# A change to a kernel

A Trainium2 kernel in Tile for eight cores. Each change is traced through the code before it is run; then its result is given, and at the end why.

## The inputs

From the reference program:

~~~python
kernel_name = 'mk_prb_d1_jaxref_r8_a4b6ab'
~~~

The reference program's inputs, by name, type and shape, before any split over the cores:

~~~text
L0_attn_hidden_states: bfloat16 [4, 256, 256]
L0_attn_w_qkv: bfloat16 [256, 8192]
L0_attn_w_z: bfloat16 [256, 4096]
L0_attn_w_b: bfloat16 [256, 32]
L0_attn_w_a: bfloat16 [256, 32]
L0_attn_w_out: bfloat16 [4096, 256]
L0_attn_conv_w: bfloat16 [8192, 4]
L0_attn_dt_bias: bfloat16 [32]
L0_attn_A_log: bfloat16 [32]
L0_attn_norm_weight: bfloat16 [128]
L0_ffn_router_w: bfloat16 [256, 8]
L0_ffn_w1: bfloat16 [8, 256, 1024]
L0_ffn_w2: bfloat16 [8, 512, 256]
L0_ffn_w_gate: bfloat16 [256, 1024]
L0_ffn_w_up: bfloat16 [256, 1024]
L0_ffn_w_down: bfloat16 [1024, 256]
~~~

## The kernel

This version passes the check below.

~~~python
import numpy as np
import ml_dtypes
import concourse.bass as bass
import concourse.tile as tile
from concourse import mybir
from concourse.kernels.custom_comms import mesh
A = mybir.AluOpType
AF = mybir.ActivationFunctionType
BF = mybir.dt.bfloat16
F32 = mybir.dt.float32
CORES = ("core_a", "core_b", "hbm")
def input_shard_spec():
    return {
        "L0_attn_w_z": (None, CORES),
        "L0_attn_w_b": (None, CORES),
        "L0_attn_w_a": (None, CORES),
        "L0_attn_w_out": (CORES, None),
        "L0_attn_dt_bias": (CORES,),
        "L0_attn_A_log": (CORES,),
        "L0_ffn_w1": (CORES, None, None),
        "L0_ffn_w2": (CORES, None, None),
        "L0_ffn_w_gate": (None, CORES),
        "L0_ffn_w_up": (None, CORES),
        "L0_ffn_w_down": (CORES, None),
    }
def bc(ap, axis, n):
    shape = list(ap.shape)
    shape[axis] = n
    return ap.broadcast_to(shape)
def _consts():
    p = np.arange(128)[:, None]
    f = np.arange(128)[None, :]
    ident = (p == f).astype(np.float32)
    sl = (p > f).astype(np.float32)
    u = (p <= f).astype(np.float32)
    neg = np.where(f < p, -30000.0, 0.0)
    nstr = np.where(f > p, -1.0, 0.0)
    c = np.arange(64)[None, :]
    q = p % 64
    ic = (q == c).astype(np.float32)
    bdn = np.where((c > q) & (c // 32 == q // 32), -1.0, 0.0)
    return np.concatenate([ident, sl, u, np.tile(neg, (1, 4)), nstr, ic, bdn], axis=1).astype(ml_dtypes.bfloat16)
def kernel(tc: tile.TileContext, ins: dict, outs: list) -> None:
    nc = tc.nc
    V, S, P, T = nc.vector, nc.scalar, nc.gpsimd, nc.tensor
    out = outs[0]
    g = lambda n: ins["L0_" + n]
    x_in = g("attn_hidden_states")
    groups = [list(range(8))]
    cdram = nc.inline_tensor(_consts(), name="cmasks")
    low_np = (np.arange(8)[None, :] < np.arange(8)[:, None]).astype(ml_dtypes.bfloat16)
    lowdram = nc.inline_tensor(np.ascontiguousarray(low_np), name="lowmask")
    with tc.sbuf_pool(name="sb", bufs=1) as sb, tc.sbuf_pool(name="wk", bufs=2) as wk, \
            tc.psum_pool(name="pa", bufs=2) as pap, tc.psum_pool(name="pg", bufs=4) as pgp, \
            tc.psum_pool(name="pf", bufs=2) as pfp:
        def pa(dtype=F32):
            return pap.tile([128, 512 if dtype == F32 else 1024], dtype, name="pa", tag="pa")
        def pg(dtype=F32):
            return pgp.tile([128, 512 if dtype == F32 else 1024], dtype, name="pg", tag="pg")
        def pf(dtype=F32):
            return pfp.tile([128, 512 if dtype == F32 else 1024], dtype, name="pf", tag="pf")
        turn = [0]
        def evx():
            turn[0] += 1
            return "AADAD"[turn[0] % 5] == "A"
        def evac(e, out, in_):
            (S.copy if e else V.tensor_copy)(out=out, in_=in_)
        act_groups = [[]]
        def grouped(**kw):
            ins_ = S.activation(**kw).ins
            if len(act_groups) > 1:
                for e in act_groups[-2]:
                    tc.add_manual_dep(ins_, e.name, mybir.DependencyInfo(mybir.DependencyClass.NoSync, mybir.DependencyReason.DATA), reason="table order")
            act_groups[-1].append(ins_)
        def expln(**kw):
            grouped(**kw)
        def silu(out, in_):
            grouped(out=out, in_=in_, func=AF.Silu)
        def evacn(e, out, in_):
            if e:
                S.activation(out=out, in_=in_, func=AF.Copy, scale=-1.0)
            else:
                V.tensor_scalar(out=out, in0=in_, scalar1=-1.0, scalar2=None, op0=A.mult)
        kt = lambda ap: ap.rearrange("(k p) c -> p k c", p=128)
        xs = sb.tile([128, 8, 256], BF, name="xs", tag="xs")
        xv = x_in[:, :, :].rearrange("b (h p) d -> p (b h) d", p=128)
        nc.sync.dma_start(out=xs[:, 0:4, :], in_=xv[:, 0:4, :])
        nc.scalar.dma_start(out=xs[:, 4:8, :], in_=xv[:, 4:8, :])
        cm = sb.tile([128, 3 * 128 + 512 + 256], BF, name="cm")
        nc.scalar.dma_start(out=cm[:], in_=cdram[:, :])
        ident, SL, U = cm[:, 0:128], cm[:, 128:256], cm[:, 256:384]
        NEG4, NSTR, IC, BDN = cm[:, 384:896], cm[:, 896:1024], cm[:, 1024:1088], cm[:, 1088:1152]
        wsm = sb.tile([128, 2, 17], BF, name="wsm")
        dtA = sb.tile([128, 2, 4], BF, name="dtA")
        P.dma_start(out=dtA[:, 0, :], in_=bc(g("attn_dt_bias")[:].rearrange("(o c) -> o c", o=1), 0, 128))
        P.dma_start(out=dtA[:, 1, :], in_=bc(g("attn_A_log")[:].rearrange("(o c) -> o c", o=1), 0, 128))
        nc.sync.dma_start(out=wsm[:, :, 9:13], in_=kt(g("attn_w_a")[:, :]))
        nc.sync.dma_start(out=wsm[:, :, 13:17], in_=kt(g("attn_w_b")[:, :]))
        pid = nc.sync.partition_id()
        wqkv, cwd = g("attn_w_qkv"), g("attn_conv_w")
        wqk = sb.tile([128, 2, 2, 256], BF, name="wqk")
        wv_ = sb.tile([128, 2, 512], BF, name="wv_")
        cw = sb.tile([128, 8, 4], BF, name="cw")
        for q in range(2):
            nc.sync.dma_start(out=wqk[:, :, q, :], in_=kt(wqkv[:, bass.ds(pid * 256 + 2048 * q, 256)]))
        for q in range(2):
            nc.sync.dma_start(out=cw[:, 2 * q:2 * q + 2, :], in_=cwd[bass.ds(pid * 256 + 2048 * q, 256), :].rearrange("(t p) j -> p t j", p=128))
        nc.sync.dma_start(out=wsm[:, :, 0:8], in_=kt(g("ffn_router_w")[:, :]))
        nc.sync.dma_start(out=wsm[:, :, 8:9], in_=kt(g("ffn_router_w")[:, bass.ds(pid, 1)]))
        lowm = sb.tile([128, 8], BF, name="lowm")
        nc.sync.dma_start(out=lowm[:], in_=bc(lowdram[bass.ds(pid, 1), :], 0, 128))
        nc.sync.dma_start(out=wv_[:], in_=kt(wqkv[:, bass.ds(pid * 512 + 4096, 512)]))
        nc.sync.dma_start(out=cw[:, 4:8, :], in_=cwd[bass.ds(pid * 512 + 4096, 512), :].rearrange("(t p) j -> p t j", p=128))
        wz = sb.tile([128, 2, 512], BF, name="wz")
        nc.sync.dma_start(out=wz[:], in_=kt(g("attn_w_z")[:, :]))
        w1 = sb.tile([128, 2, 1024], BF, name="w1")
        nc.sync.dma_start(out=w1[:], in_=g("ffn_w1")[0, :, :].rearrange("(k p) c -> p k c", p=128))
        wga, wup = sb.tile([128, 2, 128], BF, name="wga"), sb.tile([128, 2, 128], BF, name="wup")
        nc.sync.dma_start(out=wga[:], in_=kt(g("ffn_w_gate")[:, :]))
        nc.sync.dma_start(out=wup[:], in_=kt(g("ffn_w_up")[:, :]))
        w2 = sb.tile([128, 4, 256], BF, name="w2")
        nc.sync.dma_start(out=w2[:], in_=g("ffn_w2")[0, :, :].rearrange("(k p) c -> p k c", p=128))
        wdn = sb.tile([128, 256], BF, name="wdn")
        nc.sync.dma_start(out=wdn[:], in_=g("ffn_w_down")[:, :])
        wo = sb.tile([128, 4, 256], BF, name="wo")
        nc.sync.dma_start(out=wo[:], in_=kt(g("attn_w_out")[:, :]))
        nw = sb.tile([128, 1], BF, name="nw")
        nc.sync.dma_start(out=nw[:], in_=g("attn_norm_weight")[:].rearrange("(p o) -> p o", o=1))
        xo = sb.tile([128, 2, 128], BF, name="xo")
        nc.sync.dma_start(out=xo[:], in_=x_in[:, :, :].rearrange("(b e) s d -> b s e d", e=2)[bass.ds(pid // 4, 1), bass.ds(((pid // 2) % 2) * 128, 128), :, bass.ds((pid % 2) * 128, 128)].rearrange("b p e d -> (b p) e d"))
        S.preload_act_table_set("natural_log_exp_and_others")
        ones = sb.tile([128, 128], BF, name="ones")
        V.memset(ones[:], 1.0)
        mhalf = sb.tile([128, 16], F32, name="mhalf")
        V.memset(mhalf[:], -0.5)
        phalf = sb.tile([128, 16], F32, name="phalf")
        V.memset(phalf[:], 0.5)
        mx = sb.tile([128, 8, 4, 260], BF, name="mx")
        V.memset(mx[:, :, :, 0:4], 0.0)
        TTF = [sb.tile([128, 4, 4, 128], BF, name=f"TTF{c}") for c in range(2)]
        warm = pa()
        for _ in range(12):
            T.matmul(warm[:].rearrange("p (h i) -> p h i", h=4), lhsT=ones[:], rhs=bc(ones[:].unsqueeze(1), 1, 4), start=True, stop=True)
        st = sb.tile([128, 8, 6], F32, name="st")
        mv = sb.tile([128, 8, 2], F32, name="mv")
        rstd = sb.tile([128, 8], F32, name="rstd")
        nmr = sb.tile([128, 8], F32, name="nmr")
        epsc = sb.tile([128, 1], F32, name="epsc")
        V.memset(epsc[:], 1e-5)
        xn = sb.tile([128, 8, 256], BF, name="xn", tag="xn")
        xrT = sb.tile([128, 2, 1024], BF, name="xrT", tag="xrT")
        xnT = sb.tile([128, 2, 1024], BF, name="xnT")
        for hf in range(2):
            for k in range(2):
                pt = pg(BF)
                for t in range(4):
                    T.transpose(pt[:, t * 128:(t + 1) * 128], xs[:, hf * 4 + t, k * 128:(k + 1) * 128], ident)
                S.copy(out=xrT[:, k, hf * 512:(hf + 1) * 512], in_=pt[:, 0:512])
        for hf in range(2):
            hs = slice(4 * hf, 4 * hf + 4)
            for t in range(4 * hf, 4 * hf + 4):
                V.bn_stats(out=st[:, t, :], in_=xs[:, t, :])
                V.bn_aggr(out=mv[:, t, :], in_=st[:, t, :])
            expln(out=rstd[:, hs], in_=mv[:, hs, 1], func=AF.Ln, bias=epsc[:])
            expln(out=rstd[:, hs], in_=rstd[:, hs], func=AF.Exp, scale=-0.5)
            V.scalar_tensor_tensor(out=nmr[:, hs], in0=mv[:, hs, 0], scalar=-1.0, in1=rstd[:, hs], op0=A.mult, op1=A.mult)
            for t in range(4 * hf, 4 * hf + 4):
                V.tensor_scalar(out=xn[:, t, :], in0=xs[:, t, :], scalar1=rstd[:, t:t + 1], scalar2=nmr[:, t:t + 1], op0=A.mult, op1=A.add)
            for k in range(2):
                pt = pg(BF)
                for t in range(4):
                    T.transpose(pt[:, t * 128:(t + 1) * 128], xn[:, hf * 4 + t, k * 128:(k + 1) * 128], ident)
                evac(k, xnT[:, k, hf * 512:(hf + 1) * 512], pt[:, 0:512])
        ps = pa()
        for t in range(8):
            for k in range(2):
                T.matmul(ps[:, t * 17:(t + 1) * 17], lhsT=xrT[:, k, t * 128:(t + 1) * 128], rhs=wsm[:, k, :], start=(k == 0), stop=(k == 1))
        cs_ps = pa()
        for k in range(2):
            T.matmul(cs_ps[:, 0:17], lhsT=ones[:], rhs=wsm[:, k, :], start=(k == 0), stop=(k == 1))
        cs = sb.tile([128, 17], F32, name="cs")
        V.tensor_copy(out=cs[:], in_=cs_ps[:, 0:17])
        pj = sb.tile([128, 8, 17], F32, name="pj")
        pj2 = sb.tile([128, 8, 17], F32, name="pj2")
        b8 = lambda ap, n: bc(ap.unsqueeze(2), 2, n)
        V.tensor_tensor(out=pj[:], in0=ps[:, 0:136].rearrange("p (t c) -> p t c", c=17), in1=b8(rstd[:], 17), op=A.mult)
        V.tensor_tensor(out=pj2[:], in0=b8(nmr[:], 17), in1=bc(cs[:].unsqueeze(1), 1, 8), op=A.mult)
        V.tensor_tensor(out=pj[:], in0=pj[:], in1=pj2[:], op=A.add)
        def proj(ct, mk=pf, flip=0):
            w = lambda k: wqk[:, k, ct // 2, (ct % 2) * 128:(ct % 2) * 128 + 128] if ct < 4 else wv_[:, k, (ct - 4) * 128:(ct - 3) * 128]
            for hf in range(2):
                pp = mk()
                for k in range(2):
                    T.matmul(pp[:], lhsT=w(k), rhs=xnT[:, k, hf * 512:(hf + 1) * 512], start=(k == 0), stop=(k == 1))
                evac((hf + flip) % 2, mx[:, ct, 2 * hf:2 * hf + 2, 4:260], pp[:].rearrange("p (b t) -> p b t", b=2))
        for c in range(2):
            P.memset(TTF[c][64:128, :, :, 0:64], 0.0)
        dg = sb.tile([128, 8, 4, 64], BF, name="dg", tag="dg")
        for c in range(8):
            P.tensor_tensor(out=dg[:, c, :, :], in0=bc(IC.unsqueeze(1), 1, 4), in1=bc(cw[:, c, :].unsqueeze(2), 2, 64), op=A.mult)
        for ct in (0, 2, 1, 3):
            proj(ct)
        ab = sb.tile([128, 2, 8, 4], F32, name="ab")
        aa = sb.tile([128, 8, 4], F32, name="aa")
        gg = sb.tile([128, 8, 4], F32, name="gg")
        g16 = sb.tile([128, 8, 4], BF, name="g16")
        beta = sb.tile([128, 8, 4], F32, name="beta")
        lnb = sb.tile([128, 8, 4], F32, name="lnb")
        eA = sb.tile([128, 4], F32, name="eA")
        h8 = lambda ap: bc(ap.unsqueeze(1), 1, 8)
        expln(out=eA[:], in_=dtA[:, 1, :], func=AF.Exp)
        V.tensor_tensor(out=aa[:], in0=pj[:, :, 9:13], in1=h8(dtA[:, 0, :]), op=A.add)
        V.scalar_tensor_tensor(out=ab[:, 0], in0=aa[:], scalar=-1.0, in1=aa[:], op0=A.mult, op1=A.max)
        V.tensor_scalar(out=ab[:, 1], in0=pj[:, :, 13:17], scalar1=-80.0, scalar2=None, op0=A.max)
        expln(out=ab[:], in_=ab[:], func=AF.Exp, scale=-1.0)
        V.tensor_scalar(out=beta[:], in0=ab[:, 1], scalar1=1.0, scalar2=None, op0=A.add)
        expln(out=ab[:], in_=ab[:], func=AF.Ln, bias=1.0)
        V.scalar_tensor_tensor(out=gg[:], in0=aa[:], scalar=0.0, in1=ab[:, 0], op0=A.max, op1=A.add)
        V.scalar_tensor_tensor(out=gg[:], in0=gg[:], scalar=-1.0, in1=h8(eA[:]), op0=A.mult, op1=A.mult)
        V.tensor_scalar(out=lnb[:], in0=ab[:, 1], scalar1=-1.0, scalar2=None, op0=A.mult)
        V.tensor_copy(out=g16[:], in_=gg[:])
        V.reciprocal(out=beta[:], in_=beta[:])
        E = sb.tile([128, 8, 4, 128], BF, name="E")
        NA = sb.tile([128, 8, 4, 128], BF, name="NA")
        E21 = sb.tile([128, 4, 2, 4, 128], BF, name="E21")
        LO, HI = slice(0, 64), slice(64, 128)
        hv2 = (LO, HI)
        EB = sb.tile([128, 2, 4, 4, 64], BF, name="EB")
        gUc = [sb.tile([128, 4, 4, 128], BF, name="gU0", tag="sq"), sb.tile([128, 4, 4, 128], BF, name="gU1")]
        gU = lambda t: gUc[t % 2][:, t // 2]
        def decay(t):
            sg = pa()
            T.matmul(sg[:], lhsT=ident, rhs=NEG4, start=True, stop=False)
            T.matmul(sg[:], lhsT=SL, rhs=gU(t).rearrange("p h i -> p (h i)"), start=False, stop=True)
            expln(out=E[:, t], in_=sg[:].rearrange("p (h i) -> p h i", h=4), func=AF.Exp)
        def bscale(t):
            for h in range(4):
                V.tensor_scalar(out=E[:, t, h, :], in0=E[:, t, h, :], scalar1=beta[:, t, h:h + 1], scalar2=None, op0=A.mult)
            for hv in hv2:
                P.tensor_tensor(out=EB[hv, t % 2, t // 2], in0=E[hv, t, :, hv], in1=bc(BDN[hv, :].unsqueeze(1), 1, 4), op=A.mult)
        def decay21(b):
            sg = pa()
            T.matmul(sg[:].rearrange("p (h i) -> p h i", h=4), lhsT=SL, rhs=bc(g16[:, 2 * b, :].unsqueeze(2), 2, 128), start=True, stop=False)
            T.matmul(sg[:], lhsT=ones[:], rhs=gU(2 * b + 1).rearrange("p h i -> p (h i)"), start=False, stop=True)
            expln(out=E21[:, b, 0], in_=sg[:].rearrange("p (h i) -> p h i", h=4), func=AF.Exp)
        for t in (0, 4, 2, 6):
            for h in range(4):
                V.tensor_scalar(out=gU(t)[:, h, :], in0=U, scalar1=gg[:, t, h:h + 1], scalar2=None, op0=A.mult)
            decay(t)
        for t in (0, 4, 2, 6):
            bscale(t)
        for t in (1, 5, 3, 7):
            P.tensor_tensor(out=gU(t), in0=bc(U.unsqueeze(1), 1, 4), in1=bc(g16[:, t, :].unsqueeze(2), 2, 128), op=A.mult)
        for t in (1, 5, 3, 7):
            decay(t)
            decay21(t // 2)
        rw = sb.tile([128, 8], BF, name="rw")
        m8 = sb.tile([128, 8, 8], F32, name="m8")
        for t in range(8):
            V.max(out=m8[:, t, :], in_=pj[:, t, 0:8])
        d2 = sb.tile([128, 8, 2], F32, name="d2")
        V.tensor_tensor(out=d2[:, :, 0], in0=m8[:, :, 1], in1=m8[:, :, 0], op=A.subtract)
        V.tensor_tensor(out=d2[:, :, 1], in0=pj[:, :, 8], in1=m8[:, :, 0], op=A.subtract)
        expln(out=d2[:], in_=d2[:], func=AF.Exp)
        for t in (1, 5, 3, 7):
            bscale(t)
        act_groups.append([])
        KQ = sb.tile([128, 2, 2, 2, 512], BF, name="KQ", tag="KQ")
        sq = sb.tile([128, 2, 2, 2, 512], BF, name="sq", tag="sq")
        def conv_kq(kh, kq):
                ct = (1 - kq) * 2 + kh
                pc = [pg(), pg()]
                for j in range(4):
                    for a in range(2):
                        for th in range(2):
                            T.matmul(pc[a][hv2[th], :].rearrange("p (b t) -> p b t", b=2), lhsT=dg[hv2[a], ct, j, :], rhs=mx[hv2[a], ct, 2 * th:2 * th + 2, 1 + j:257 + j], start=(j == 0), stop=(j == 3), tile_position=(64 * a, 64 * th))
                for a in range(2):
                    silu(out=KQ[:, kh, kq, a, :], in_=pc[a][:])
                V.tensor_tensor(out=sq[:, kh, kq], in0=KQ[:, kh, kq], in1=KQ[:, kh, kq], op=A.mult)
        with tc.high_priority(offset=120):
            for kh in range(2):
                for kq in range(2):
                    conv_kq(kh, kq)
        pss = [pg(), pg()]
        for kh in range(2):
            for kq in range(2):
                for bl in range(2):
                    for c in range(2):
                        col = ((bl * 2 + c) * 2 + kh) * 2 + kq
                        o = bl * 256 + c * 128
                        for a in range(2):
                            for th in range(2):
                                T.matmul(pss[th][:, col:col + 1], lhsT=sq[hv2[th], kh, kq, a, o:o + 128], rhs=ones[hv2[th], 0:1], start=(a == 0), stop=(a == 1), tile_position=(64 * th, 0))
        ssq = sb.tile([128, 4, 2, 2, 2], F32, name="ssq")
        for th in range(2):
            V.tensor_scalar(out=ssq[:, 2 * th:2 * th + 2].rearrange("p b c k q -> p (b c k q)"), in0=pss[th][:, 0:16], scalar1=1e-6, scalar2=None, op0=A.add)
        rk2 = sb.tile([128, 4, 2, 2], F32, name="rk2")
        V.reciprocal(out=rk2[:], in_=ssq[:, :, :, :, 0])
        rki = sb.tile([128, 4, 2, 2], F32, name="rki")
        P.tensor_tensor(out=rki[:], in0=ssq[:, :, :, :, 0], in1=phalf[:].rearrange("p (b c k) -> p b c k", b=4, c=2), op=A.pow)
        rqc = sb.tile([128, 4, 2, 2], F32, name="rqc")
        G1 = sb.tile([128, 4, 2, 2, 256], BF, name="G1")
        G2 = sb.tile([128, 4, 2, 2, 128], BF, name="G2")
        XTA = [sb.tile([128, 4, 2, 2, 64], BF, name=f"XTA{c}") for c in range(2)]
        def gscale(e, out, in_, sc):
            if e:
                S.activation(out=out, in_=in_, func=AF.Copy, scale=sc)
            else:
                V.tensor_scalar(out=out, in0=in_, scalar1=sc, scalar2=None, op0=A.mult)
        def gram(bl, c):
            n = 256 if c == 0 else 128
            G = G1 if c == 0 else G2
            o = bl * 256 + c * 128
            for kh in range(2):
                pp = [pg(), pg()]
                pv = [p_[:, 0:2 * n].rearrange("p (q t) -> p q t", q=2) for p_ in pp]
                for a in range(2):
                    for th in range(2):
                        T.matmul(pv[th], lhsT=KQ[hv2[th], kh, 0, a, o:o + 128], rhs=KQ[hv2[th], kh, :, a, o:o + n], start=(a == 0), stop=(a == 1), tile_position=(64 * th, 0))
                for th in range(2):
                    b = 2 * th + bl
                    gscale((kh + th) % 2, G[:, b, kh], pv[th], rk2[:, b, c, kh:kh + 1])
            for b in (bl, bl + 2):
                t = 2 * b + c
                for hv in hv2:
                    V.tensor_tensor(out=XTA[c][hv, b], in0=bc(G[hv, b, :, 0:1, hv], 2, 2), in1=EB[hv, c, b].rearrange("p (s m) j -> p s m j", s=2), op=A.mult)
        km = lambda ap: ap.rearrange("p (k m) i -> p k m i", k=2)
        def np_(t):
            b, c = t // 2, t % 2
            for q, dst in ((0, NA), (1, E)):
                src = G1[:, b, :, q, 0:128] if c == 0 else G2[:, b, :, q, :]
                P.tensor_tensor(out=km(dst[:, t]), in0=bc(src.unsqueeze(2), 2, 2), in1=km(E[:, t]), op=A.mult)
        def np21(b):
            for h in range(4):
                V.tensor_scalar(out=E21[:, b, 0, h, :], in0=E21[:, b, 0, h, :], scalar1=beta[:, 2 * b, h:h + 1], scalar2=None, op0=A.mult)
            for q in (1, 0):
                P.tensor_tensor(out=km(E21[:, b, q]), in0=bc(G1[:, b, :, q:q + 1, 128:256], 2, 2), in1=km(E21[:, b, 0]), op=A.mult)
        for bl in range(2):
            gram(bl, 0)
        vv = sb.tile([128, 8, 4, 128], BF, name="vv")
        vs = vv
        zs = sb.tile([128, 8, 512], BF, name="zs")
        act = sb.tile([128, 5, 1024], BF, name="act")
        xnR = sb.tile([128, 2, 1024], BF, name="xnR")
        def vconv(b):
            pc = [pf(), pf()]
            for c in range(2):
                for h in range(4):
                    o = (c * 4 + h) * 64
                    for j in range(4):
                        for a in range(2):
                            T.matmul(pc[a][:, o:o + 64], lhsT=mx[hv2[a], 4 + h, b, c * 128 + 1 + j:c * 128 + 129 + j], rhs=dg[hv2[a], 4 + h, j, :], start=(j == 0), stop=(j == 3), tile_position=(64 * a, 0))
            for a in range(2):
                silu(out=vv[:, 2 * b:2 * b + 2, :, 64 * a:64 * a + 64], in_=pc[a][:].rearrange("p (c h x) -> p c h x", c=2, h=4))
            for t in (2 * b, 2 * b + 1):
                for kh in range(2):
                    V.tensor_scalar(out=vs[:, t, 2 * kh:2 * kh + 2, :], in0=vv[:, t, 2 * kh:2 * kh + 2, :], scalar1=rki[:, t // 2, t % 2, kh:kh + 1], scalar2=None, op0=A.mult)
        def zproj(t):
            pz = pf()
            for k in range(2):
                T.matmul(pz[:], lhsT=xnT[:, k, t * 128:(t + 1) * 128], rhs=wz[:, k, :], start=(k == 0), stop=(k == 1))
            silu(out=zs[:, t, :], in_=pz[:])
        def glu(i, hf, mk):
            tk = slice(hf * 512, hf * 512 + 512)
            pgt = mk()
            for k in range(2):
                lw = w1[:, k, i * 128:(i + 1) * 128] if i < 4 else wga[:, k, :]
                T.matmul(pgt[:], lhsT=lw, rhs=xnT[:, k, tk], start=(k == 0), stop=(k == 1))
            sgl = wk.tile([128, 512], BF, name="sgl", tag="sgl")
            silu(out=sgl[:], in_=pgt[:])
            pu = mk()
            for k in range(2):
                lw = w1[:, k, 512 + i * 128:512 + (i + 1) * 128] if i < 4 else wup[:, k, :]
                T.matmul(pu[:], lhsT=lw, rhs=(xnR if i < 4 else xnT)[:, k, tk], start=(k == 0), stop=(k == 1))
            V.tensor_tensor(out=act[:, i, tk], in0=pu[:], in1=sgl[:], op=A.mult)
        def route():
            rt1 = sb.tile([128, 8, 8], F32, name="rt1")
            rt2 = sb.tile([128, 8, 8], F32, name="rt2")
            own = bc(pj[:, :, 8:9], 2, 8)
            V.tensor_tensor(out=rt1[:], in0=pj[:, :, 0:8], in1=own, op=A.is_equal)
            V.tensor_tensor(out=rt1[:], in0=rt1[:], in1=h8(lowm[:]), op=A.mult)
            V.tensor_tensor(out=rt2[:], in0=pj[:, :, 0:8], in1=own, op=A.is_gt)
            V.tensor_tensor(out=rt1[:], in0=rt1[:], in1=rt2[:], op=A.add)
            rank = sb.tile([128, 8], F32, name="rank")
            V.tensor_reduce(out=rank[:], in_=rt1[:], axis=mybir.AxisListType.X, op=A.add)
            den = sb.tile([128, 8], F32, name="den")
            V.tensor_scalar(out=den[:], in0=d2[:, :, 0], scalar1=1.0, scalar2=None, op0=A.add)
            V.reciprocal(out=den[:], in_=den[:])
            V.scalar_tensor_tensor(out=rank[:], in0=rank[:], scalar=1.5, in1=d2[:, :, 1], op0=A.is_lt, op1=A.mult)
            V.tensor_tensor(out=rw[:], in0=rank[:], in1=den[:], op=A.mult)
            rwb = sb.tile([128, 1024], BF, name="rwb")
            for hf in range(2):
                pw = pf()
                for t in range(4):
                    T.matmul(pw[:, t * 128:(t + 1) * 128], lhsT=bc(rw[:, 4 * hf + t:4 * hf + t + 1], 1, 128), rhs=ident, start=True, stop=True)
                S.copy(out=rwb[:, hf * 512:(hf + 1) * 512], in_=pw[:])
                for k in range(2):
                    P.tensor_tensor(out=xnR[:, k, hf * 512:(hf + 1) * 512], in0=xnT[:, k, hf * 512:(hf + 1) * 512], in1=rwb[:, hf * 512:(hf + 1) * 512], op=A.mult)
        wos = sb.tile([128, 4, 256], BF, name="wos")
        nwf = sb.tile([128, 1], F32, name="nwf")
        def prep():
            V.tensor_scalar(out=rqc[:], in0=ssq[:, :, :, :, 1], scalar1=1.28e-4, scalar2=None, op0=A.mult)
            V.tensor_copy(out=nwf[:], in_=nw[:])
            V.tensor_scalar(out=wos[:], in0=wo[:], scalar1=nwf[:, 0:1], scalar2=None, op0=A.mult)
        def lv0(c, p, st_):
            B0 = st_["B0"]
            for r in range(2):
                ps_ = pg()
                pv = ps_[:].rearrange("p (b m x) -> p b m x", b=2, m=2)
                for bi in range(2):
                    b = p + 2 * bi
                    for i in range(2):
                        tp = (64 * r, 64 * i)
                        T.matmul(pv[hv2[i], bi, :, 0:64], lhsT=IC[hv2[r], :], rhs=XTA[c][hv2[r], b, i, :, :], start=True, stop=True, tile_position=tp)
                        for m in range(2):
                            T.matmul(pv[hv2[i], bi, m, 64:128], lhsT=XTA[c][hv2[r], b, i, m, :], rhs=IC[hv2[r], :], start=True, stop=True, tile_position=tp)
                evac(evx(), B0[:, p::2, r], pv)
        def lv1(c, b, st_):
            B0, A1 = st_["B0"], st_["A1"]
            for r in range(2):
                ps_ = pg()
                pv = ps_[:, 0:384].rearrange("p (m x) -> p m x", m=2)
                for i in range(2):
                    tp = (64 * r, 64 * i)
                    T.matmul(pv[hv2[i], :, 64:128], lhsT=IC[hv2[r], :], rhs=B0[hv2[r], b, i, :, 0:64], start=True, stop=True, tile_position=tp, skip_group_check=True)
                    T.matmul(pv[hv2[i], :, 64:128], lhsT=IC[hv2[r], :], rhs=bc(IC[hv2[r], :].unsqueeze(1), 1, 2), start=False, stop=True, tile_position=tp, skip_group_check=True)
                    for m in range(2):
                        Xb, XTb = B0[hv2[r], b, i, m, 64:128], B0[hv2[r], b, i, m, 0:64]
                        T.matmul(pv[hv2[i], m, 0:64], lhsT=Xb, rhs=XTb, start=True, stop=True, tile_position=tp, skip_group_check=True)
                        T.matmul(pv[hv2[i], m, 128:192], lhsT=XTb, rhs=Xb, start=True, stop=True, tile_position=tp, skip_group_check=True)
                evac(evx(), A1[:, b, r], pv)
        def lvg(c, b, src, dst):
            for r in range(2):
                ps_ = pg()
                pv = ps_[:, 0:384].rearrange("p (m x) -> p m x", m=2)
                for i in range(2):
                    tp = (64 * r, 64 * i)
                    for m in range(2):
                        s_ = src[hv2[r], b, i, m, :]
                        T.matmul(pv[hv2[i], m, 0:128], lhsT=s_[:, 128:192], rhs=s_[:, 0:128], start=True, stop=True, tile_position=tp, skip_group_check=True)
                        T.matmul(pv[hv2[i], m, 128:192], lhsT=s_[:, 0:64], rhs=s_[:, 128:192], start=True, stop=True, tile_position=tp, skip_group_check=True)
                    T.matmul(pv[hv2[i], :, 64:128], lhsT=IC[hv2[r], :], rhs=src[hv2[r], b, i, :, 64:128], start=False, stop=True, tile_position=tp, skip_group_check=True)
                evac(evx(), dst[:, b, r], pv)
        def lv4(c, p, st_):
            A3, B4 = st_["A3"], st_["B4"]
            for r in range(2):
                ps_ = pg()
                pv = ps_[:].rearrange("p (b m x) -> p b m x", b=2, m=2)
                for bi in range(2):
                    b = p + 2 * bi
                    for i in range(2):
                        tp = (64 * r, 64 * i)
                        for m in range(2):
                            s_ = A3[hv2[r], b, i, m, :]
                            T.matmul(pv[hv2[i], bi, m, 0:64], lhsT=s_[:, 128:192], rhs=s_[:, 64:128], start=True, stop=True, tile_position=tp, skip_group_check=True)
                            T.matmul(pv[hv2[i], bi, m, 64:128], lhsT=s_[:, 0:64], rhs=s_[:, 128:192], start=True, stop=True, tile_position=tp, skip_group_check=True)
                        T.matmul(pv[hv2[i], bi, :, 0:64], lhsT=IC[hv2[r], :], rhs=A3[hv2[r], b, i, :, 64:128], start=False, stop=True, tile_position=tp, skip_group_check=True)
                        T.matmul(pv[hv2[i], bi, :, 64:128], lhsT=IC[hv2[r], :], rhs=bc(IC[hv2[r], :].unsqueeze(1), 1, 2), start=False, stop=True, tile_position=tp, skip_group_check=True)
                evac(evx(), B4[:, p::2, r], pv)
        def lv5(c, p, st_):
            B4, TS = st_["B4"], st_["TS"]
            for r in range(2):
                ps_ = pg()
                pv = ps_[:].rearrange("p (b m x) -> p b m x", b=2, m=2)
                for bi in range(2):
                    b = p + 2 * bi
                    for i in range(2):
                        tp = (64 * r, 64 * i)
                        for m in range(2):
                            tt, xi = B4[hv2[r], b, i, m, 0:64], B4[hv2[r], b, i, m, 64:128]
                            T.matmul(pv[hv2[i], bi, m, 0:64], lhsT=xi, rhs=tt, start=True, stop=True, tile_position=tp)
                            T.matmul(pv[hv2[i], bi, m, 64:128], lhsT=tt, rhs=xi, start=True, stop=True, tile_position=tp)
                bs, hs = slice(p, 4, 2), slice(2 * r, 2 * r + 2)
                e_ = evx()
                evac(e_, TS[:, bs, hs, :], pv[:, :, :, 64:128])
                evac(e_, TTF[c][LO, bs, hs, 0:64], pv[LO, :, :, 0:64])
                evac(e_, TTF[c][HI, bs, hs, 64:128], pv[HI, :, :, 0:64])
        def mrg1(c, p, st_):
            TS, W = st_["TS"], st_["W"]
            bs = slice(p, 4, 2)
            for a in range(2):
                r0, r1 = slice(64 * a, 64 * a + 32), slice(64 * a + 32, 64 * a + 64)
                ps_ = pg()
                pv = ps_[:, 0:256].rearrange("p (b h x) -> p b h x", b=2, h=4)
                for bi in range(2):
                    for h in range(4):
                        b = p + 2 * bi
                        T.matmul(pv[r1, bi, h, :], lhsT=NA[r0, 2 * b + c, h, r1], rhs=TS[r0, b, h, 0:32], start=True, stop=True, tile_position=(64 * a, 64 * a + 32))
                evacn(a, W[r1, bs], pv[r1])
        def mrg2(c, p, st_):
            TS, W = st_["TS"], st_["W"]
            bs = slice(p, 4, 2)
            for a in range(2):
                r0, r1 = slice(64 * a, 64 * a + 32), slice(64 * a + 32, 64 * a + 64)
                ps_ = pg()
                pv = ps_[:, 0:256].rearrange("p (b h x) -> p b h x", b=2, h=4)
                if a == 0:
                    ps3 = pg()
                    pv3 = ps3[:, 0:256].rearrange("p (b h x) -> p b h x", b=2, h=4)
                for bi in range(2):
                    for h in range(4):
                        b = p + 2 * bi
                        if a == 0:
                            T.matmul(pv3[r1, bi, h, :], lhsT=TTF[c][r1, b, h, r1], rhs=W[r1, b, h, :], start=True, stop=True, tile_position=(32, 32))
                        T.matmul(pv[r0, bi, h, :], lhsT=W[r1, b, h, :], rhs=TTF[c][r1, b, h, r1], start=True, stop=True, tile_position=(64 * a + 32, 64 * a))
                if a == 0:
                    evac(1, TS[r1, bs, :, 0:32], pv3[r1])
                evac(0, TTF[c][r0, bs, :, r1], pv[r0])
        def mrg3(c, p, st_):
            TS, W6 = st_["TS"], st_["W6"]
            ps_ = pg()
            pv = ps_[:].rearrange("p (b h x) -> p b h x", b=2, h=4)
            for bi in range(2):
                for h in range(4):
                    b = p + 2 * bi
                    T.matmul(pv[HI, bi, h, :], lhsT=NA[LO, 2 * b + c, h, HI], rhs=TS[LO, b, h, :], start=True, stop=True, tile_position=(0, 64))
            evacn(p, W6[HI, p::2], pv[HI])
        def mrg4(c, p, st_):
            W6 = st_["W6"]
            ps_ = pg()
            pv = ps_[:].rearrange("p (b h x) -> p b h x", b=2, h=4)
            for bi in range(2):
                for h in range(4):
                    b = p + 2 * bi
                    T.matmul(pv[LO, bi, h, :], lhsT=W6[HI, b, h, :], rhs=TTF[c][HI, b, h, HI], start=True, stop=True, tile_position=(64, 0))
            evac(1 - p, TTF[c][LO, p::2, :, HI], pv[LO])
        def wave_tiles(c):
            mk = lambda n, sh: sb.tile([128, 4] + sh, BF, name=f"{n}_{c}", tag="sq" if n == "A1" else n)
            return {"B0": mk("B0", [2, 2, 128]), "A1": mk("A1", [2, 2, 192]), "B2": mk("B2", [2, 2, 192]), "A3": mk("A3", [2, 2, 192]),
                    "B4": mk("B4", [2, 2, 128]), "TS": mk("TS", [4, 64]), "W": mk("W", [4, 32]), "W6": mk("W6", [4, 64])}
        def levels(c, st_):
            for p in range(2):
                lv0(c, p, st_)
            for b in (0, 2, 1, 3):
                lv1(c, b, st_)
            for b in (0, 2, 1, 3):
                lvg(c, b, st_["A1"], st_["B2"])
            for b in (0, 2, 1, 3):
                lvg(c, b, st_["B2"], st_["A3"])
            for f in (lv4, lv5):
                for p in range(2):
                    f(c, p, st_)
        def merges(c, st_):
            for f in (mrg1, mrg2, mrg3, mrg4):
                for p in range(2):
                    f(c, p, st_)
        part = sb.tile([128, 2, 4, 256], BF, name="part", tag="xrT")
        Y = sb.tile([128, 8, 4, 128], BF, name="Y", tag="KQ")
        R1 = sb.tile([128, 4, 4, 128], BF, name="R1")
        po_, rr_, og_ = {}, {}, {}
        def ysolve(t, mk):
            b, c = t // 2, t % 2
            py = mk()
            rhs = vs[:, t] if c == 0 else R1[:, b]
            for h in range(4):
                T.matmul(py[:, h * 128:(h + 1) * 128], lhsT=TTF[c][:, b, h, :], rhs=rhs[:, h, :], start=True, stop=True)
            evac(b % 2, Y[:, t].rearrange("p h c -> p (h c)"), py[:])
        def cross(b, mk):
            px = mk()
            for h in range(4):
                T.matmul(px[:, h * 128:(h + 1) * 128], lhsT=E21[:, b, 0, h, :], rhs=Y[:, 2 * b, h, :], start=True, stop=True)
            V.tensor_tensor(out=R1[:, b].rearrange("p h c -> p (h c)"), in0=vs[:, 2 * b + 1].rearrange("p h c -> p (h c)"), in1=px[:], op=A.subtract)
        def ocalc(t, mk):
            b, c = t // 2, t % 2
            po = mk()
            po_[t] = po
            for h in range(4):
                hs = slice(h * 128, (h + 1) * 128)
                T.matmul(po[:, hs], lhsT=E[:, t, h, :], rhs=Y[:, t, h, :], start=True, stop=(c == 0))
                if c == 1:
                    T.matmul(po[:, hs], lhsT=E21[:, b, 1, h, :], rhs=Y[:, 2 * b, h, :], start=False, stop=True)
            ss = wk.tile([128, 4], F32, name="ss", tag="ss", bufs=4)
            junk = wk.tile([128, 128], BF, name="junk", tag="junk")
            for h in range(4):
                S.activation(out=junk[:], in_=po[:, h * 128:(h + 1) * 128], func=AF.Square, accum_out=ss[:, h:h + 1])
            rr = wk.tile([128, 2, 2], F32, name="rr", tag="rr", bufs=4)
            V.scalar_tensor_tensor(out=rr[:], in0=ss[:].rearrange("p (k h) -> p k h", k=2), scalar=1.0 / 128, in1=bc(rqc[:, b, c, :].unsqueeze(2), 2, 2), op0=A.mult, op1=A.add)
            r = wk.tile([128, 4], F32, name="r", tag="r", bufs=4)
            P.tensor_tensor(out=r[:], in0=rr[:].rearrange("p k h -> p (k h)"), in1=mhalf[:, 0:4], op=A.pow)
            rr_[t] = r
        def ogate(t):
            og = zs[:, t, :]
            for h in range(4):
                hs = slice(h * 128, (h + 1) * 128)
                V.scalar_tensor_tensor(out=og[:, hs], in0=po_[t][:, hs], scalar=rr_[t][:, h:h + 1], in1=zs[:, t, hs], op0=A.mult, op1=A.mult)
            og_[t] = og
        def oproj(t, mk, mk2):
            pt = mk(BF)
            for h in range(4):
                T.transpose(pt[:, h * 128:(h + 1) * 128], og_[t][:, h * 128:(h + 1) * 128], ident)
            oT = wk.tile([128, 512], BF, name="oT", tag="oT", bufs=2)
            S.copy(out=oT[:], in_=pt[:, 0:512])
            tk = slice(t * 128, (t + 1) * 128)
            pr = mk2()
            for i in range(5):
                T.matmul(pr[:, 0:256], lhsT=act[:, i, tk], rhs=w2[:, i, :] if i < 4 else wdn[:], start=(i == 0), stop=False)
            for h in range(4):
                T.matmul(pr[:, 0:256], lhsT=oT[:, h * 128:(h + 1) * 128], rhs=wos[:, h, :], start=False, stop=(h == 3))
            evac(t % 2, part[:, t // 2 % 2, t // 4 * 2 + t % 2, :], pr[:, 0:256])
        def exchange(e):
            parts = sb.tile([128, 8, 128], BF, name=f"parts{e}")
            every = sb.tile([128, 8, 128], BF, name=f"every{e}")
            fin = sb.tile([128, 128], BF, name=f"fin{e}")
            mesh.tile_mesh_alltoall_device(tc, parts[:], part[:, e].rearrange("p t (s c) -> p (t s) c", s=2), "R p S c -> S p R c", replica_groups=groups)
            pq = pa()
            T.matmul(pq[:, 0:128], lhsT=ident, rhs=xo[:, e, :], start=True, stop=False)
            for r in range(8):
                T.matmul(pq[:, 0:128], lhsT=ident, rhs=parts[:, r, :], start=False, stop=(r == 7))
            V.tensor_copy(out=fin[:], in_=pq[:, 0:128])
            mesh.tile_mesh_allgather_device(tc, every[:], fin[:], "R p c -> S p R c", replica_groups=groups)
            for b2 in range(2):
                (nc.scalar if e and b2 else nc.sync).dma_start(out=out[2 * b2 + e, :, :].rearrange("(c p) d -> p c d", p=128), in_=every[:, 4 * b2:4 * b2 + 4].rearrange("p (c s) x -> p c (s x)", s=2))
        st0 = wave_tiles(0)
        levels(0, st0)
        for t in (0, 4, 2, 6):
            np_(t)
        merges(0, st0)
        for bl in range(2):
            gram(bl, 1)
        st1 = wave_tiles(1)
        levels(1, st1)
        for t in (1, 5, 3, 7):
            np_(t)
        merges(1, st1)
        for h in range(4):
            proj(4 + h, pf, h)
        route()
        prep()
        def solve(b):
            ysolve(2 * b, pg)
            np21(b)
            cross(b, pg)
            ysolve(2 * b + 1, pg)
            for t in (2 * b, 2 * b + 1):
                ocalc(t, pg)
                ogate(t)
        for b in (0, 2, 1, 3):
            vconv(b)
            for t in (2 * b, 2 * b + 1):
                zproj(t)
        for b in (0, 2, 1, 3):
            solve(b)
        for i in (4, 0, 1, 2, 3):
            for hf in range(2):
                glu(i, hf, pf)
        for e in range(2):
            for t in (2 * e, 2 * e + 1, 2 * e + 4, 2 * e + 5):
                oproj(t, pa, pf)
            exchange(e)
~~~

## The check

Each version is built for the chip and then run in the instruction-level simulator with its race detector on. The run must end, and the outputs must be finite and agree with the reference within bounds. A version can fail by a data race, a semaphore race, a deadlock, NaN or inf, wrong values, a read of memory that it has not written, or a refusal by the build. The simulator fills memory that was never written with NaN and refuses most reads of bytes that still belong to an earlier tile. Tile gives a tile its slot at its first write; tiles of one tag take their slots in the order in which the code first writes them, while other ready work may be reordered; a deadlock over slots is found when the kernel is built.

## Change 1, to the kernel above

~~~diff
--- before.py
+++ after.py
@@ -226,7 +226,7 @@
         LO, HI = slice(0, 64), slice(64, 128)
         hv2 = (LO, HI)
         EB = sb.tile([128, 2, 4, 4, 64], BF, name="EB")
-        gUc = [sb.tile([128, 4, 4, 128], BF, name="gU0", tag="sq"), sb.tile([128, 4, 4, 128], BF, name="gU1")]
+        gUc = [sb.tile([128, 4, 4, 128], BF, name="gU0", tag="xs"), sb.tile([128, 4, 4, 128], BF, name="gU1", tag="xn")]
         gU = lambda t: gUc[t % 2][:, t // 2]
         def decay(t):
             sg = pa()
@@ -243,27 +243,6 @@
             T.matmul(sg[:].rearrange("p (h i) -> p h i", h=4), lhsT=SL, rhs=bc(g16[:, 2 * b, :].unsqueeze(2), 2, 128), start=True, stop=False)
             T.matmul(sg[:], lhsT=ones[:], rhs=gU(2 * b + 1).rearrange("p h i -> p (h i)"), start=False, stop=True)
             expln(out=E21[:, b, 0], in_=sg[:].rearrange("p (h i) -> p h i", h=4), func=AF.Exp)
-        for t in (0, 4, 2, 6):
-            for h in range(4):
-                V.tensor_scalar(out=gU(t)[:, h, :], in0=U, scalar1=gg[:, t, h:h + 1], scalar2=None, op0=A.mult)
-            decay(t)
-        for t in (0, 4, 2, 6):
-            bscale(t)
-        for t in (1, 5, 3, 7):
-            P.tensor_tensor(out=gU(t), in0=bc(U.unsqueeze(1), 1, 4), in1=bc(g16[:, t, :].unsqueeze(2), 2, 128), op=A.mult)
-        for t in (1, 5, 3, 7):
-            decay(t)
-            decay21(t // 2)
-        rw = sb.tile([128, 8], BF, name="rw")
-        m8 = sb.tile([128, 8, 8], F32, name="m8")
-        for t in range(8):
-            V.max(out=m8[:, t, :], in_=pj[:, t, 0:8])
-        d2 = sb.tile([128, 8, 2], F32, name="d2")
-        V.tensor_tensor(out=d2[:, :, 0], in0=m8[:, :, 1], in1=m8[:, :, 0], op=A.subtract)
-        V.tensor_tensor(out=d2[:, :, 1], in0=pj[:, :, 8], in1=m8[:, :, 0], op=A.subtract)
-        expln(out=d2[:], in_=d2[:], func=AF.Exp)
-        for t in (1, 5, 3, 7):
-            bscale(t)
         act_groups.append([])
         KQ = sb.tile([128, 2, 2, 2, 512], BF, name="KQ", tag="KQ")
         sq = sb.tile([128, 2, 2, 2, 512], BF, name="sq", tag="sq")
@@ -299,6 +278,29 @@
         rki = sb.tile([128, 4, 2, 2], F32, name="rki")
         P.tensor_tensor(out=rki[:], in0=ssq[:, :, :, :, 0], in1=phalf[:].rearrange("p (b c k) -> p b c k", b=4, c=2), op=A.pow)
         rqc = sb.tile([128, 4, 2, 2], F32, name="rqc")
+        for t in (1, 5, 3, 7):
+            P.tensor_tensor(out=gU(t), in0=bc(U.unsqueeze(1), 1, 4), in1=bc(g16[:, t, :].unsqueeze(2), 2, 128), op=A.mult)
+        act_groups.append([])
+        for t in (0, 4, 2, 6):
+            for h in range(4):
+                V.tensor_scalar(out=gU(t)[:, h, :], in0=U, scalar1=gg[:, t, h:h + 1], scalar2=None, op0=A.mult)
+            decay(t)
+        for t in (0, 4, 2, 6):
+            bscale(t)
+        for t in (1, 5, 3, 7):
+            decay(t)
+            decay21(t // 2)
+        rw = sb.tile([128, 8], BF, name="rw")
+        m8 = sb.tile([128, 8, 8], F32, name="m8")
+        for t in range(8):
+            V.max(out=m8[:, t, :], in_=pj[:, t, 0:8])
+        d2 = sb.tile([128, 8, 2], F32, name="d2")
+        V.tensor_tensor(out=d2[:, :, 0], in0=m8[:, :, 1], in1=m8[:, :, 0], op=A.subtract)
+        V.tensor_tensor(out=d2[:, :, 1], in0=pj[:, :, 8], in1=m8[:, :, 0], op=A.subtract)
+        expln(out=d2[:], in_=d2[:], func=AF.Exp)
+        for t in (1, 5, 3, 7):
+            bscale(t)
+        act_groups.append([])
         G1 = sb.tile([128, 4, 2, 2, 256], BF, name="G1")
         G2 = sb.tile([128, 4, 2, 2, 128], BF, name="G2")
         XTA = [sb.tile([128, 4, 2, 2, 64], BF, name=f"XTA{c}") for c in range(2)]
@@ -329,14 +331,15 @@
             b, c = t // 2, t % 2
             for q, dst in ((0, NA), (1, E)):
                 src = G1[:, b, :, q, 0:128] if c == 0 else G2[:, b, :, q, :]
-                P.tensor_tensor(out=km(dst[:, t]), in0=bc(src.unsqueeze(2), 2, 2), in1=km(E[:, t]), op=A.mult)
+                (V if q else P).tensor_tensor(out=km(dst[:, t]), in0=bc(src.unsqueeze(2), 2, 2), in1=km(E[:, t]), op=A.mult)
         def np21(b):
             for h in range(4):
                 V.tensor_scalar(out=E21[:, b, 0, h, :], in0=E21[:, b, 0, h, :], scalar1=beta[:, 2 * b, h:h + 1], scalar2=None, op0=A.mult)
             for q in (1, 0):
                 P.tensor_tensor(out=km(E21[:, b, q]), in0=bc(G1[:, b, :, q:q + 1, 128:256], 2, 2), in1=km(E21[:, b, 0]), op=A.mult)
-        for bl in range(2):
-            gram(bl, 0)
+        for c in range(2):
+            for bl in range(2):
+                gram(bl, c)
         vv = sb.tile([128, 8, 4, 128], BF, name="vv")
         vs = vv
         zs = sb.tile([128, 8, 512], BF, name="zs")
@@ -527,23 +530,12 @@
         def wave_tiles(c):
             mk = lambda n, sh: sb.tile([128, 4] + sh, BF, name=f"{n}_{c}", tag="sq" if n == "A1" else n)
             return {"B0": mk("B0", [2, 2, 128]), "A1": mk("A1", [2, 2, 192]), "B2": mk("B2", [2, 2, 192]), "A3": mk("A3", [2, 2, 192]),
-                    "B4": mk("B4", [2, 2, 128]), "TS": mk("TS", [4, 64]), "W": mk("W", [4, 32]), "W6": mk("W6", [4, 64])}
-        def levels(c, st_):
-            for p in range(2):
-                lv0(c, p, st_)
-            for b in (0, 2, 1, 3):
-                lv1(c, b, st_)
-            for b in (0, 2, 1, 3):
-                lvg(c, b, st_["A1"], st_["B2"])
-            for b in (0, 2, 1, 3):
-                lvg(c, b, st_["B2"], st_["A3"])
-            for f in (lv4, lv5):
-                for p in range(2):
-                    f(c, p, st_)
-        def merges(c, st_):
-            for f in (mrg1, mrg2, mrg3, mrg4):
-                for p in range(2):
-                    f(c, p, st_)
+                    "B4": mk("B4", [2, 2, 128]), "TS": mk(f"TS{c}", [4, 64]), "W": mk("W", [4, 32]), "W6": mk("W6", [4, 64])}
+        def each(f, c, *a):
+            return lambda: [f(c, b, *a) for b in ((0, 2, 1, 3) if f in (lv1, lvg) else (0, 1))]
+        def stages(c, st_):
+            return [each(lv0, c, st_), each(lv1, c, st_), each(lvg, c, st_["A1"], st_["B2"]), each(lvg, c, st_["B2"], st_["A3"])] + \
+                [each(f, c, st_) for f in (lv4, lv5, mrg1, mrg2, mrg3, mrg4)]
         part = sb.tile([128, 2, 4, 256], BF, name="part", tag="xrT")
         Y = sb.tile([128, 8, 4, 128], BF, name="Y", tag="KQ")
         R1 = sb.tile([128, 4, 4, 128], BF, name="R1")
@@ -610,18 +602,15 @@
             mesh.tile_mesh_allgather_device(tc, every[:], fin[:], "R p c -> S p R c", replica_groups=groups)
             for b2 in range(2):
                 (nc.scalar if e and b2 else nc.sync).dma_start(out=out[2 * b2 + e, :, :].rearrange("(c p) d -> p c d", p=128), in_=every[:, 4 * b2:4 * b2 + 4].rearrange("p (c s) x -> p c (s x)", s=2))
-        st0 = wave_tiles(0)
-        levels(0, st0)
-        for t in (0, 4, 2, 6):
+        sg0 = stages(0, wave_tiles(0))
+        sg1 = stages(1, wave_tiles(1))
+        for t in (0, 4, 2, 6, 1, 5, 3, 7):
             np_(t)
-        merges(0, st0)
-        for bl in range(2):
-            gram(bl, 1)
-        st1 = wave_tiles(1)
-        levels(1, st1)
-        for t in (1, 5, 3, 7):
-            np_(t)
-        merges(1, st1)
+        for i in range(len(sg0) + 1):
+            if i < len(sg0):
+                sg0[i]()
+            if i:
+                sg1[i - 1]()
         for h in range(4):
             proj(4 + h, pf, h)
         route()
~~~

### Trace

1. The hunks, in the diff's order:
 - `gUc`: gU0 moves from tag "sq" to "xs", and gU1 from its own tag to "xn".
 - The decay/bscale/`d2` block is removed between `eA` work and the conv. `rw`, `m8`, `d2` move with it.
 - The block returns after `rqc`, between two new `act_groups.append([])` calls, with the Pool writes of odd gU first.
 - `np_`: the q=1 product moves from `P` to `V`.
 - `gram(bl, c)` now runs for both c up front.
 - TS gets tags "TS0" and "TS1"; `levels`/`merges` become `each`/`stages` lists.
 - The driver calls `np_` for all eight t, then interleaves wave 0 with wave 1 one stage behind. Tags B0, sq (A1), B2, A3, B4, W, W6 stay one-slot and shared by both waves.

2. Tag "xs". xs is `[128, 8, 256]` BF, 8·256·2 = 4096 bytes per partition. gU0 is 4·4·128·2 = 4096. Does anything read xs after gU0's first write? The readers of xs are the transposes into `xrT`, `bn_stats`, and the `tensor_scalar` into `xn`, all earlier in the code. The residual in `exchange` reads `xo`, a separate tile. gU0's first write, `V.tensor_scalar(out=gU(0)...)`, comes later and waits for the release of xs. Those readers need nothing from gU0.

3. Tag "xn". xn is also 4096 bytes, as is gU1. Its readers are the transposes into `xnT`; later code reads `xnT` or `xnR`, which are other tiles. gU1 is first written by `P.tensor_tensor(out=gU(t)...)` after those transposes in the code. Pool reads `U` and `g16`, both SBUF, so the operands are legal.

4. Does each moved read still have a writer before it? `gg`, `g16`, `beta` are written before the `E` allocation. `decay(t)` for t = 0,4,2,6 reads gU0 slices 0,2,1,3, each filled four heads at a time just before. `decay(1)` reads gU1 slice 0, filled by the Pool loop. `decay21(0)` reads `g16[:, 0]` and `gU(1)`. `bscale(t)` runs after `decay(t)` for every t, filling `E` and `EB[hv, t % 2, t // 2]` for both parities. After the block, `d2` is read only in `route`, still later. `G1`, `G2`, `XTA` are allocated after the block and nothing in it names them.

5. Activation order. Group 0 holds the layer-norm and beta/gate Ln/Exp. Group 1 is the conv silus. Group 2 is decay, decay21 and `d2` Exp. Group 3 is the later silus. Each edge goes from a new instruction to the group before. Can these edges and the slots form a cycle? A decay `sg` holds a `pa` slot until its Exp, which follows all eight conv silus. Those silus need `pg` slots, `mx`, `dg` and group 0. `pg` tiles written before conv are only transpose outputs, and `mx` arrives through `pf`. None needs `pa` beyond `ps` and `cs_ps`, which are read by VectorE before any decay. A `vconv` pair holds both `pf` slots until group-3 silus, which wait for group 2; group 2 uses only `pa`. No cycle closes.

6. Does returning to Exp after Silu give a wrong table? The Trainium skill's ScalarE page warns that a function missing from the active set yields silent garbage, and states that a compiler pass puts a load before every activation that needs one. The kernel preloads one set only, so its silus already rest on such loads. The extra switches cost time only.

7. `high_priority` conv. With the decay block below it, the conv may move ahead only of already independent work. `sq` is now the first tile of its own tag, with A1_0 and A1_1 behind it: 8192 bytes against 4·2·2·192·2 = 6144. A1_0's first write is in `lv1`, after the `pss` matmuls that read sq. Those matmuls need no A1, so the release is reachable.

8. Both `gram` passes early. `gram(bl, 1)` reads `KQ[..., o:o + 128]` with o = 128 or 384, `rk2[:, b, 1, ...]` and `EB[hv, 1, b]`, all written (step 4). It writes G2 and XTA[1], which are not shared with c = 0. KQ's tag successor Y is first written in `ysolve`, after all grams. `pv` for n = 128 fills 256 of 512 columns of each `pg` tile. Each row tile th keeps its own `pp[th]`, so two row tiles do not meet in one bank.

9. `np_`. For q=0, Pool reads `E[:, t]` into NA. For q=1, VectorE overwrites `E[:, t]` in place. Is that a write-after-read race across engines? E is a Tile tile, both accesses are traced, and the VectorE write gets a dependency on the Pool read. In-place hazard on VectorE: output and in1 have the same pattern, and `tensor_tensor` has no split 2-port mode, so each element is read before its own write. Both SBUF inputs start at partition 0, so the two-quadrant hang is absent. The loop covers t = 0,4,2,6,1,5,3,7 after G1, G2 and every bscale. The levels do not read E or NA; `mrg1` and `mrg3` read NA afterwards.

10. The lists: `each(lvg, c, A1, B2)` gives `f(c, b, src, dst)` for b in 0,2,1,3, and lv1 gets the same four. The other functions get p = 0,1. Each `each` call binds its own f and c, so there is no late-binding mistake. `stages` has 4 + 6 = 10 entries; the driver runs i = 0..10.

11. Slots by hand.
 - i=0: lv0(0) writes B0_0.
 - i=1: lv1(0) reads B0_0 into A1_0; then lv0(1) writes B0_1, with B0_0 finished.
 - i=2: A1_0→B2_0; lv1(1) writes A1_1, with A1_0 finished.
 - i=3: B2_0→A3_0; then A1_1→B2_1.
 - i=4: lv4(0) A3_0→B4_0; then B2_1→A3_1.
 - i=5: lv5(0) reads B4_0 and writes TS_0; lv4(1) writes B4_1.
 - i=6: mrg1(0) writes W_0; lv5(1) writes TS_1. TS_0 is still live until mrg3(0) at i=8, and separate tags cover that.
 - i=7: mrg2(0) reads W_0 last; mrg1(1) writes W_1.
 - i=8: mrg3(0) writes W6_0; mrg2(1).
 - i=9: mrg4(0) reads W6_0 last; mrg3(1) writes W6_1.
 - i=10: mrg4(1).
 In every shared tag the last wave-0 read precedes the first wave-1 write in code order, so no slot waits on later work.

12. Is anything read in W_1 or W6_1 that was not written? mrg1 writes W at partitions 32–63 and 96–127, and mrg2 reads exactly those `r1` slices. mrg3 writes `W6[HI, p::2]` and mrg4 reads `W6[HI, b]` with b = p, p+2. TTF[0] and TTF[1] are distinct.

13. PSUM in the interleave: each stage evacuates its own `pg` tiles, and mrg2 holds at most two at once (pv and pv3 for a = 0). With four slots and both waves in code order, a waiting tile depends only on earlier evacuations. Row tiles r = 0 and 1 still write separate tiles.

14. Space: gU1's own 4096 bytes go and a second TS of 4·64·2 = 512 bytes arrives, so SBUF use falls by 3584 bytes.

15. Weighing: no fault was found. The riskiest new access is wave 1 overwriting one-slot tiles while wave 0 still runs, especially TS; the line `"TS": mk(f"TS{c}", [4, 64])` and the one-stage lag `sg1[i - 1]()` close it. The remaining doubt is the scheduler's handling of the alternating activation groups. The forecast is a pass.

Verdict before the run: it passes the check (chance of passing: 90 in 100).

### Result

The version passed the check.

## Why change 1 passed

A near version deadlocked:

~~~text
concourse.bass_interp.DeadlockException: Deadlock detected!
Tile TS_1_755 (needed by I-1839, InstTensorCopy from kernel.py::67) is waiting for a slot of tag 'TS' of pool 'sb' (bufs=1); all of that tag's slots are held by TS_0_747.
Tile pg_1903 (needed by I-1904, InstMatmult from kernel.py::507) is waiting for a slot of tag 'pg' (without tag= or offset=, a tile's tag is its name) of pool 'pg' (bufs=4); all of that tag's slots are held by pg_1822, pg_1842, pg_1862, pg_1882.
[cut]
~~~

From that version to this one:

~~~diff
--- before.py
+++ after.py
@@ -531,5 +531,5 @@
             mk = lambda n, sh: sb.tile([128, 4] + sh, BF, name=f"{n}_{c}", tag="sq" if n == "A1" else n)
             return {"B0": mk("B0", [2, 2, 128]), "A1": mk("A1", [2, 2, 192]), "B2": mk("B2", [2, 2, 192]), "A3": mk("A3", [2, 2, 192]),
-                    "B4": mk("B4", [2, 2, 128]), "TS": mk("TS", [4, 64]), "W": mk("W", [4, 32]), "W6": mk("W6", [4, 64])}
+                    "B4": mk("B4", [2, 2, 128]), "TS": mk(f"TS{c}", [4, 64]), "W": mk("W", [4, 32]), "W6": mk("W6", [4, 64])}
         def each(f, c, *a):
             return lambda: [f(c, b, *a) for b in ((0, 2, 1, 3) if f in (lv1, lvg) else (0, 1))]
~~~

The likeliest place to break was a one-slot tag shared by two interleaved waves. `lv5` writes TS, and its last reader is `mrg3` (`rhs=TS[LO, b, h, :]`). With wave 1 one stage behind, `lv5` of wave 1 is issued at i=6, while `mrg3` of wave 0 comes at i=8. `"TS": mk(f"TS{c}", [4, 64])` gives each wave its own slot, so wave 1's first TS write waits for no wave-0 read.

The near version differs only there: both waves used tag "TS" with `bufs=1`. Its message says TS_1_755, needed by a tensor copy, waits for the slot held by TS_0_747, and that a matmul's pg_1903 waits while four pg tiles hold every slot. Likely the held tiles include `lv5` outputs of wave 1 that cannot be evacuated into TS_1, and the blocked matmul belongs to the later merges of wave 0 that must finish before TS_0 is released; the message does not name those roles and is cut.

The rule comes from the message and the code order: a tile's first write must not precede, in the code, the last use of the tile holding its slot when the work between needs slots held behind that write. B0, A1, B2, A3, B4, W and W6 keep that order under the one-stage lag.

The trace in hindsight. The forecast was right. Step 11 decided it: it places TS_0 live until `mrg3` at i=8, with wave 1's `lv5` at i=6, and names the separate tags. The near run confirms that this was the risk.

Step 14 is false: it counts the second TS as "4·64·2 = 512 bytes". `mk` puts `[128, 4]` before `[4, 64]`, so TS takes 4·4·64·2 = 2048 bytes per partition, and SBUF use falls by 4096 − 2048 = 2048 bytes, not 3584. The use still falls, so the verdict is not touched. The sizes in step 7 hold: sq is 2·2·2·512·2 = 8192 bytes and A1 is 4·2·2·192·2 = 6144.

Step 5 says "`pg` tiles written before conv are only transpose outputs", which holds. The pass settles the doubt about the alternating activation groups in the simulator; the chip was not run.

To carry over. When two passes over one-slot tags are interleaved, list for each tag the last read of the first pass and the first write of the second in code order; a tile whose life spans more stages than the lag can deadlock on a shared slot when the work between needs slots held behind that first write, and a tag of its own cures it.
